# A change to a kernel

A Trainium2 kernel in raw Bass. Each change is traced through the code before it is run; then its result is given, and at the end why.

## The inputs

From the reference program:

~~~python
kernel_name = 'mk_xattn_seq_d1_seqx_r2_4e2fd5'
_drawn_inputs = setup_inputs
def setup_inputs(seed: int=0):
    np.random.seed(seed)
    _w = jnp.asarray
    def _rec_inputs():
        import jax
        import jax.numpy as jnp
        _rk = jax.random.key(seed)
        x = 7.22e-05 + 1 * jax.random.normal(jax.random.fold_in(_rk, 1), (32, 512, 512), jnp.float32)
        _lenS = 512 - jax.random.randint(jax.random.fold_in(_rk, 7), (32,), 0, max(1, 512 // 4) + 1, jnp.int32)
        _lenS2 = 512 - jax.random.randint(jax.random.fold_in(_rk, 8), (32,), 0, max(1, 512 // 4) + 1, jnp.int32)
        _ctx_1024P = jax.random.normal(jax.random.fold_in(_rk, 11), (32, 16, 512), jnp.float32)
        _ctx_1024c = jax.random.dirichlet(jax.random.fold_in(_rk, 511), 0.3 * jnp.ones((16,), jnp.float32), (32, 512))
        _ctx_1024t = jnp.einsum('bsk,bkd->bsd', _ctx_1024c, _ctx_1024P)
        _ctx_1024t = _ctx_1024t * jax.lax.rsqrt(jnp.mean(jnp.square(_ctx_1024t)) + 1e-12) * 0.953939
        ctx_1024 = 4.13588e-05 + 0.999923 * (_ctx_1024t + 0.3 * jax.random.normal(jax.random.fold_in(_rk, 611), (32, 512, 512), jnp.float32))
        return (x, ctx_1024)
    x, ctx_1024 = _rec_inputs()
    def _L0_xattn_setup():
        import jax, jax.numpy as jnp
        import numpy as np
        NH = 16
        key = jax.random.key(seed)
        ks = jax.random.split(key, 5)
        B, N, D = (4, 1024, 512)
        return {'tgt': jax.random.normal(ks[0], (B, N, D), dtype=jnp.float32), 'memory': jax.random.normal(ks[1], (B, N, D), dtype=jnp.float32), 'Wq': jax.random.normal(ks[2], (D, D), dtype=jnp.float32) * (1.0 / np.sqrt(D)), 'Wk': jax.random.normal(ks[3], (D, D), dtype=jnp.float32) * (1.0 / np.sqrt(D)), 'Wv': jax.random.normal(ks[4], (D, D), dtype=jnp.float32) * (1.0 / np.sqrt(D))}
    _L0_xattn_all = _L0_xattn_setup()
    _L0_xattn_in = {k: v for k, v in _L0_xattn_all.items() if k in ('Wq', 'Wk', 'Wv')}
    del _L0_xattn_all
    return {'x': x, 'ctx_1024': ctx_1024, 'L0_xattn_Wq': _L0_xattn_in['Wq'], 'L0_xattn_Wk': _L0_xattn_in['Wk'], 'L0_xattn_Wv': _L0_xattn_in['Wv']}
def setup_inputs(seed=0):
    import zlib
    import numpy as np
    out = dict(_drawn_inputs(seed))
    spreads = {}
    factors = {}
    for name, (base, spread) in spreads.items():
        noise = np.random.default_rng([zlib.crc32(name.encode()), seed]).standard_normal(out[name].shape)
        drawn = base * np.exp(spread * noise) if base else spread * noise
        out[name] = jnp.asarray(drawn.astype(out[name].dtype))
    for name, factor in factors.items():
        out[name] = (out[name] * factor).astype(out[name].dtype)
    return out
~~~

## The kernel

This version passes the check below. Lines that stand in the diff are not repeated here, as marked.

~~~python
from contextlib import ExitStack
import concourse.bass as bass
from concourse import mybir
F32 = mybir.dt.float32
F32R = mybir.dt.float32r
ALU = mybir.AluOpType
ACT = mybir.ActivationFunctionType
AX_X = mybir.AxisListType.X
P = 128
# ... lines 10 to 314 stand in the diff
                dve.wait_ge(exp_ready, j * HEADS + (g + 1) * HPG)
                cols = slice(g * HPG, (g + 1) * HPG)
                nc.vector.reciprocal(recip[:, cols], row_sum[:, cols]).then_inc(recip_ready, 1)
            def copy_att_t(j, g):
                dve.wait_ge(att_t_summed, j * HG + g + 1)
                nc.vector.tensor_copy(att_t[:, g, :], att_t_ps[:, g, :]).then_inc(att_t_ready, 1)
# ... lines 321 to 358 stand in the diff
    import concourse.bacc as _bacc
    from concourse import mybir as _mybir
    from concourse.bass_utils import run_bass_kernel_spmd as _run
    nc = _bacc.Bacc("TRN2", target_bir_lowering=False, num_devices=1)
    arrays, args = {}, []
    for name in _INS:
        a = _np.ascontiguousarray(inputs[name])
        arrays[f"in_{name}_dram"] = a
        args.append(nc.dram_tensor(f"in_{name}_dram", a.shape, _mybir.dt.from_np(a.dtype), kind="ExternalInput").ap())
    shape = arrays["in_x_dram"].shape
    out = nc.dram_tensor("out_0_dram", shape, _mybir.dt.float32, kind="ExternalOutput").ap()
    cross_attention_add(nc, *args, out)
    r = _run(nc, [arrays], core_ids=[0])
    return r.results[0]["out_0_dram"]
~~~

## The check

Each version is built for the chip and then run in the instruction-level simulator with its race detector on. The run must end, and the outputs must be finite and agree with the reference within bounds. A version can fail by a data race, a semaphore race, a deadlock, NaN or inf, wrong values, a read of memory that it has not written, or a refusal by the build. The simulator fills memory that was never written with NaN and refuses most reads of bytes that still belong to an earlier tile. The race detector takes semaphore waits and drains, with what follows from them, as order. Queue order serves between TensorE's matmuls and transposes, except in the row-tile case below; on another engine it does not order a compute instruction's write after an earlier compute instruction's read, whatever the distance. It also counts as data races, when nothing orders them, two engines on one PSUM bank and 32-partition quadrant, reads included; two matmuls from different row tiles of one tiling mode into one bank and quadrant; and two Pool instructions in which different Q7 cores both read or both write the same 16 partitions, the cores being counted from each operand's start partition. A wait on an engine's compute instruction covers its earlier compute instructions. Most reads of SBUF or PSUM bytes last written under another tensor's name are refused, padding included.

## Change 1, to the kernel above

~~~diff
--- before.py
+++ after.py
@@ -10,305 +10,463 @@
 HEADS = 16
 DK = 32
 HPG = P // DK
-BPG = 4
+BPS = 2
+ROWS = 2
 def cross_attention_add(nc, x, ctx, wq, wk, wv, out):
     B, N, D = x.shape
     T = N // P
     C = D // P
     HG = HEADS // HPG
-    AHEAD = 3
-    MAX_AHEAD = 3
-    S_BANKS = AHEAD + 1
-    PT_SLOTS = HPG + 2
-    Q_SLOTS = 2 * HPG
+    GROUPS = B // BPS
+    SLOTS = GROUPS + 1
+    PAIR = 2
+    PAIRS = HEADS // PAIR
+    S_BANKS = 4
+    PT_BANK, BACK_BANK, ATT_T_BANK = 4, 6, 7
+    PT_SLOTS = 6
     WARM_UP = 13
     SCALE = float(DK) ** -0.5
     HI, LO = 0, 1
     PASSES = ((HI, HI), (HI, LO), (LO, HI))
-    COPIES = 8
-    BPC = B // COPIES
+    POOL_GROUPS = (1, 3, 5, 7, 10, 12, 14)
+    DVE_GROUPS = (0, 2, 4, 6, 8, 9, 11, 13, 15)
+    WHOLE_POOL_GROUPS = (2, 5, 8, 11, 14)
+    WHOLE_DVE_GROUPS = (0, 1, 3, 4, 6, 7, 9, 10, 12, 13, 15)
+    LAST_HALF = T // ROWS - 1
     assert T == 4 and C == 4 and HG == 4 and N == 512 and D == HEADS * DK
-    x0_rows = x[0].rearrange("(j p) d -> p j d", p=P)
-    x_whole = x.rearrange("(s b) (u n) d -> s b u (n d)", s=COPIES, u=16)
-    out_whole = out.rearrange("(s b) (u n) d -> s b u (n d)", s=COPIES, u=16)
-    out_rows = out.rearrange("b (j p) d -> p j b d", p=P)
+    x_rows = x.rearrange("b (j p r) d -> p j b r d", p=P, r=ROWS)
+    out_rows = out.rearrange("b (j p r) d -> p j b r d", p=P, r=ROWS)
     with ExitStack() as stack:
         def sb(name, shape, dtype=F32, where=stack):
             return where.enter_context(nc.sbuf_tensor(name, shape, dtype))
         def sem(name):
             return stack.enter_context(nc.semaphore(name))
-        x0_raw = sb("x0_raw", [P, T, D])
-        ctx_raw = sb("ctx_raw", [P, T, D])
-        wq_raw = sb("wq_raw", [P, C, D])
-        wk_raw = sb("wk_raw", [P, C, D])
-        wv_raw = sb("wv_raw", [P, C, D])
-        x0_t = sb("x0_t", [P, C, 2, N], F32R)
-        wk_t = sb("wk_t", [P, C, 2, D], F32R)
-        w_t = sb("w_t", [P, C, 2, D], F32R)
-        ctx_t = sb("ctx_t", [P, C, 2, N], F32R)
+        WQ_RAW, WK_RAW, CTX_RAW, WV_RAW, WK_T, CTX_T, WV_T = 7, 8, 9, 10, 11, 13, 15
+        with ExitStack() as early:
+            sb("low_slots", [P, WQ_RAW, BPS, ROWS, D], where=early)
+            wq_raw = sb("wq_raw", [P, C, D], where=early)
+            wk_raw = sb("wk_raw", [P, C, D], where=early)
+            ctx_raw = sb("ctx_raw", [P, T, D], where=early)
+            wv_raw = sb("wv_raw", [P, C, D], where=early)
+            wk_t = sb("wk_t", [P, C, 2, D], F32R, where=early)
+            ctx_t = sb("ctx_t", [P, C, 2, N], F32R, where=early)
+            wv_t = sb("wv_t", [P, C, 2, D], F32R, where=early)
+        slots = sb("slots", [P, SLOTS, BPS, ROWS, D])
+        ident = sb("ident", [P, P])
+        x0_q = sb("x0_q", [P, 2, C, 2, P], F32R)
+        q_raw = sb("q_raw", [P, D])
+        wq_t = sb("wq_t", [P, C, 2, D], F32R)
+        k_t = sb("k_t", [P, HG, 2, N], F32R)
+        v = sb("v", [P, T, D])
         probs = sb("probs", [P, 2, N])
         probs_t = sb("probs_t", [P, PT_SLOTS, T, P])
-        ident = sb("ident", [P, P])
-        q_t = sb("q_t", [P, HG, N])
-        q_diag = sb("q_diag", [P, 2, Q_SLOTS, P], F32R)
-        k_t = sb("k_t", [P, HG, 2, N], F32R)
-        v = sb("v", [P, T, D])
         att_t = sb("att_t", [P, HG, P])
-        att = sb("att", [P, T, D])
+        att = sb("att", [P, D])
         neg_max = sb("neg_max", [P, HEADS])
         row_sum = sb("row_sum", [P, HEADS])
         recip = sb("recip", [P, HEADS])
+        last_att = slots[:, 0, 0, :, :].rearrange("p r d -> p (r d)")
         bank = stack.enter_context(nc.psum_tensor("bank", [P, 8, 512], F32))
-        PT_BANK, ATT_T_BANK, ATT_BANK = S_BANKS, S_BANKS + 2, S_BANKS + 3
         att_t_ps = bank[:, ATT_T_BANK, :].rearrange("p (g n) -> p g n", g=HG)
-        att_ps = bank[:, ATT_BANK, :]
-        ctx_loaded, wk_loaded, x0_loaded, wq_loaded, wv_loaded = (
-            sem(n) for n in ("ctx_loaded", "wk_loaded", "x0_left_loaded", "wq_first_loaded", "wv_loaded"))
-        wq_rest_loaded, x0_right_loaded = sem("wq_rest_loaded"), sem("x0_right_loaded")
-        copied = [sem(f"copied{s}") for s in range(COPIES)]
-        accumulated = sem("accumulated")
-        ident_ready, q_zeroed = sem("ident_ready"), sem("q_zeroed")
+        x0_loaded, wk_loaded, ctx_loaded, wv_loaded = (
+            sem(n) for n in ("x0_loaded", "wk_loaded", "ctx_loaded", "wv_loaded"))
+        wq_loaded = [sem("wq_first_loaded"), sem("wq_rest_loaded")]
+        loaded = [[sem(f"loaded{J}_{g}") for g in range(GROUPS)] for J in range(T // ROWS)]
+        added = [sem(f"added{g}") for g in range(GROUPS)]
+        stored = [sem(f"stored{g}") for g in range(GROUPS)]
+        ident_ready = sem("ident_ready")
         bank_filled, dve_evacuated, act_evacuated = sem("bank_filled"), sem("dve_evacuated"), sem("act_evacuated")
-        values_begun = sem("values_begun")
-        q_hi_ready, q_lo_ready = sem("q_hi_ready"), sem("q_lo_ready")
         scores_ready, max_ready, exp_ready = sem("scores_ready"), sem("max_ready"), sem("exp_ready")
         transposed, probs_t_ready = sem("transposed"), sem("probs_t_ready")
         att_t_summed, att_t_ready = sem("att_t_summed"), sem("att_t_ready")
-        att_back, recip_ready, att_ready = sem("att_back"), sem("recip_ready"), sem("att_ready")
-        STEPS = (["warm up", "wq_t", "wq_t", "x0_t", "x0_t", "x0_t", "x0_t", "queries", "wq_t", "queries", "wq_t"]
-                 + ["wk_t", "wk_t", "queries", "wk_t", "wk_t", "ctx_t", "queries", "ctx_t", "ctx_t", "ctx_t"]
-                 + ["keys", "wv_t", "wv_t", "keys", "wv_t", "wv_t", "keys", "lay out queries", "keys"]
-                 + ["begin values", "first scores", "values", "values", "values", "values"])
-        VALUES_BANK = S_BANKS
-        EVACUATION = {"queries": "act", "values": "dve"}
-        jobs, job_bank, jobs_of, steps = [], [], {}, []
-        for what in STEPS:
-            if what in ("warm up", "lay out queries", "begin values", "first scores"):
-                steps.append(what)
-            else:
-                i = len(jobs_of.setdefault(what, []))
-                jobs_of[what].append(len(jobs))
-                steps.append(len(jobs))
-                job_bank.append(VALUES_BANK + i if what == "values" else len(jobs) % 8)
-                jobs.append((what, i, EVACUATION.get(what, "split")))
-        last_job = {what: numbers[-1] + 1 for what, numbers in jobs_of.items()}
-        OPERANDS = {"queries": ("x0_t", "wq_t"), "keys": ("ctx_t", "wk_t"), "values": ("ctx_t", "wv_t")}
-        by_act = [how in ("split", "act") for *_, how in jobs]
-        by_dve = [how in ("split", "dve") for *_, how in jobs]
-        def emptied(eng, n):
-            eng.wait_ge(act_evacuated, sum(by_act[:n]))
-            eng.wait_ge(dve_evacuated, sum(by_dve[:n]))
-        def job_dest(n):
-            kind, i, how = jobs[n]
-            if how == "split":
-                to = {"wq_t": w_t, "x0_t": x0_t, "wk_t": wk_t, "ctx_t": ctx_t, "wv_t": w_t, "keys": k_t}[kind]
-                if kind in ("wq_t", "wk_t"):
-                    return to[:, :, HI, i * P:(i + 1) * P], to[:, :, LO, i * P:(i + 1) * P]
-                return to[:, i, HI, :], to[:, i, LO, :]
-            return q_t[:, i, :] if kind == "queries" else v[:, i, :]
-        def as_dest(ps, dest):
-            return ps.rearrange("p (c n) -> p c n", n=P) if len(dest.shape) == 3 else ps
-        def laid_out_at(more):
-            return [h for h in range(HPG // 2, HEADS, HPG) if h + Q_SLOTS < HEADS or more]
+        att_back, recip_ready, att_ready, att_ps_ready = (
+            sem("att_back"), sem("recip_ready"), sem("att_ready"), sem("att_ps_ready"))
+        JOBS = [("x0_t", 0, 0), ("wq_t", 0, 1), ("wq_t", 1, 2), ("wq_t", 2, 3), ("wq_t", 3, 4), ("q", 0, 5),
+                ("wk_t", 0, 6), ("ctx_t", 0, 7), ("q_t", 0, 0), ("ctx_t", 1, 1), ("ctx_t", 2, 2), ("ctx_t", 3, 3),
+                ("k_t", 0, 4), ("wk_t", 1, 5), ("k_t", 1, 6), ("wk_t", 2, 7), ("wk_t", 3, 4), ("wv_t", 0, 5),
+                ("k_t", 2, 6), ("wv_t", 1, 7), ("wv_t", 2, 7), ("k_t", 3, 6), ("wv_t", 3, 7),
+                ("x0_t", 1, 6), ("v", 0, 7), ("v", 1, 6), ("v", 2, 7), ("v", 3, 6),
+                ("q", 1, 6), ("q_t", 1, 0)]
+        for j in range(2, T):
+            JOBS += [("x0_t", j, 0), ("q", j, 1), ("q_t", j, 2)]
+        number = {(what, i): n for n, (what, i, _) in enumerate(JOBS)}
+        BY_ACT = [what != "v" for what, *_ in JOBS]
+        BY_DVE = [what != "q" for what, *_ in JOBS]
+        def job_bank(what, i):
+            return bank[:, JOBS[number[what, i]][-1], :]
+        def dest(what, i, half):
+            if what in ("x0_t", "q_t"):
+                return x0_q[:, i % 2, :, half, :]
+            if what in ("wq_t", "wk_t"):
+                return {"wq_t": wq_t, "wk_t": wk_t}[what][:, :, half, i * P:(i + 1) * P]
+            return {"ctx_t": ctx_t, "wv_t": wv_t, "k_t": k_t}[what][:, i, half, :]
+        def as_dest(ps, to):
+            return ps.rearrange("p (c n) -> p c n", n=P) if len(to.shape) == 3 else ps
+        def emptied(eng, what, i):
+            n = number[what, i] + 1
+            eng.wait_ge(act_evacuated, sum(BY_ACT[:n]))
+            eng.wait_ge(dve_evacuated, sum(BY_DVE[:n]))
+        def scores_through(j, h):
+            return h // HPG + 1 if j == 0 else HG + (j - 1) * PAIRS + h // PAIR + 1
+        def slot_of(J, g):
+            return g if J == 0 else (g - 1) % SLOTS
+        def rows_of(J, g, r):
+            return slots[:, slot_of(J, g), :, r, :]
         block = stack.enter_context(nc.Block())
         @block.sync
         def _(sp):
+            def load(J, g):
+                sp.dma_start(slots[:, slot_of(J, g), :, :, :], x_rows[:, J, 2 * g:2 * g + 2, :, :]).then_inc(
+                    loaded[J][g], 16)
+            def store_row(r, g):
+                sp.wait_ge(added[g], r + 1)
+                sp.dma_start(out_rows[:, 0, 2 * g:2 * g + 2, r, :], rows_of(0, g, r)).then_inc(stored[g], 16)
+            def store_slot(g):
+                sp.wait_ge(added[g], ROWS + 1)
+                sp.dma_start(out_rows[:, LAST_HALF, 2 * g:2 * g + 2, :, :],
+                             slots[:, slot_of(LAST_HALF, g), :, :, :]).then_inc(stored[g], 16)
+            def reload(g):
+                sp.wait_ge(stored[slot_of(LAST_HALF, g)], ROWS * 16)
+                load(LAST_HALF, g)
             wq_rows = wq.rearrange("(t p) d -> p t d", p=P)
-            sp.dma_start(wq_raw[:, 0:2, :], wq_rows[:, 0:2, :]).then_inc(wq_loaded, 16)
-            for cols, loads in ((slice(0, D // 2), x0_loaded), (slice(D // 2, D), x0_right_loaded)):
-                sp.dma_start(x0_raw[:, :, cols], x0_rows[:, :, cols]).then_inc(loads, 16)
-            sp.dma_start(wq_raw[:, 2:, :], wq_rows[:, 2:, :]).then_inc(wq_rest_loaded, 16)
-            for rows, to, loads in ((wk, wk_raw, wk_loaded), (ctx[0], ctx_raw, ctx_loaded), (wv, wv_raw, wv_loaded)):
-                sp.dma_start(to[:, :, :], rows.rearrange("(t p) d -> p t d", p=P)).then_inc(loads, 16)
-            for s in range(COPIES):
-                for b in range(BPC):
-                    sp.dma_start(out_whole[s, b, :, :], x_whole[s, b, :, :]).then_inc(copied[s], 16)
-            sp.wait_ge(accumulated, T * COPIES * 16)
+            sp.dma_start(slots[:, 0, 0, :, :], x_rows[:, 0, 0, :, :]).then_inc(x0_loaded, 16)
+            sp.dma_start(wq_raw[:, 0:2, :], wq_rows[:, 0:2, :]).then_inc(wq_loaded[0], 16)
+            sp.dma_start(wq_raw[:, 2:, :], wq_rows[:, 2:, :]).then_inc(wq_loaded[1], 16)
+            sp.dma_start(wk_raw[:, :, :], wk.rearrange("(t p) d -> p t d", p=P)).then_inc(wk_loaded, 16)
+            sp.dma_start(ctx_raw[:, :, :], ctx[0].rearrange("(p t) d -> p t d", p=P)).then_inc(ctx_loaded, 16)
+            sp.dma_start(wv_raw[:, :, :], wv.rearrange("(t p) d -> p t d", p=P)).then_inc(wv_loaded, 16)
+            sp.dma_start(slots[:, 0, 1, :, :], x_rows[:, 0, 1, :, :]).then_inc(loaded[0][0], 16)
+            for g in range(1, GROUPS):
+                if g == WQ_RAW:
+                    sp.wait_ge(bank_filled, number["wq_t", C - 1] + 1)
+                if g == WK_RAW:
+                    sp.wait_ge(bank_filled, number["wk_t", C - 1] + 1)
+                if g == WV_RAW:
+                    sp.wait_ge(bank_filled, number["wv_t", C - 1] + 1)
+                if g == WK_T:
+                    sp.wait_ge(bank_filled, number["k_t", HG - 1] + 1)
+                if g == CTX_T:
+                    sp.wait_ge(bank_filled, number["v", T - 1] + 1)
+                load(0, g)
+            load(LAST_HALF, 0)
+            LAG = 3
+            for g in range(GROUPS):
+                store_row(0, g)
+            for g in range(GROUPS):
+                store_row(1, g)
+                if g >= LAG:
+                    reload(g - LAG + 1)
+            for g in range(GROUPS - LAG + 1, GROUPS):
+                reload(g)
+            for g in range(GROUPS):
+                store_slot(g)
+            for g in range(GROUPS):
+                sp.wait_ge(stored[g], (ROWS + 1) * 16)
         @block.gpsimd
         def _(pool):
             nc.gpsimd.memset(ident[:, :], 0.0).then_inc(ident_ready, 1)
             pool.wait_ge(ident_ready, 1)
             nc.gpsimd.affine_select(out=ident[:, :], in_=ident[:, :], compare_op=ALU.not_equal, fill=1.0, base=0,
                                     pattern=[[-1, P]], channel_multiplier=1).then_inc(ident_ready, 1)
-            nc.gpsimd.memset(q_diag[:, :, :, :].bitcast(F32), 0.0).then_inc(q_zeroed, 1)
-            for j in range(T):
-                pool.wait_ge(att_ready, j + 1)
-                for s in range(COPIES):
-                    pool.wait_ge(copied[s], BPC * 16)
-                    pool.dma_start(out_rows[:, j, s * BPC:(s + 1) * BPC, :],
-                                   att[:, j, :].unsqueeze(1).to_broadcast([P, BPC, D]),
-                                   accum_op=ALU.add).then_inc(accumulated, 16)
+            for r in range(ROWS):
+                pool.wait_ge(att_ready, r + 1)
+                for g in POOL_GROUPS:
+                    pool.wait_ge(loaded[0][g], 16)
+                    xs = rows_of(0, g, r)
+                    nc.gpsimd.tensor_tensor(xs, xs, att[:, :].unsqueeze(1).to_broadcast([P, BPS, D]),
+                                            ALU.add).then_inc(added[g], 1)
+            pool.wait_ge(att_ready, T)
+            for g in WHOLE_POOL_GROUPS:
+                pool.wait_ge(loaded[LAST_HALF][g], 16)
+                xs = slots[:, slot_of(LAST_HALF, g), :, :, :].rearrange("p b r d -> p b (r d)")
+                nc.gpsimd.tensor_tensor(xs, xs, last_att.unsqueeze(1).to_broadcast([P, BPS, ROWS * D]),
+                                        ALU.add).then_inc(added[g], 1)
         @block.tensor
         def _(pe):
             mm = nc.tensor.matmul
-            inputs = {("wq_t", 0): wq_loaded, ("wq_t", 2): wq_rest_loaded, ("x0_t", 0): x0_loaded,
-                      ("x0_t", C // 2): x0_right_loaded, ("wk_t", 0): wk_loaded, ("ctx_t", 0): ctx_loaded,
-                      ("wv_t", 0): wv_loaded}
-            raws = {"wq_t": wq_raw, "x0_t": x0_raw, "wk_t": wk_raw, "ctx_t": ctx_raw, "wv_t": wv_raw}
-            def bank_free(n):
-                users = [m + 1 for m in range(n) if job_bank[m] == job_bank[n]]
+            raws = {"wq_t": wq_raw, "wk_t": wk_raw, "ctx_t": ctx_raw, "wv_t": wv_raw}
+            def bank_free(what, i):
+                n = number[what, i]
+                users = [m for m in range(n) if JOBS[m][-1] == JOBS[n][-1]]
                 if users:
-                    emptied(pe, users[-1])
-            def products(n, chunks):
-                kind, i, _ = jobs[n]
-                if 0 in chunks:
-                    bank_free(n)
-                tile = slice(i * P, (i + 1) * P)
-                for c in chunks:
-                    a_job, b_job = (jobs_of[operand] for operand in OPERANDS[kind])
-                    b_job = b_job[c if kind == "values" else i]
-                    if i == 0 or c == 0:
-                        emptied(pe, max(a_job[c], b_job) + 1)
+                    emptied(pe, *JOBS[users[-1]][:2])
+            def turn(what, i):
+                ps = job_bank(what, i)
+                bank_free(what, i)
+                for m in range(C):
+                    if what == "x0_t":
+                        raw = slots[:, slot_of(i // ROWS, 0), 0, i % ROWS, m * P:(m + 1) * P]
+                    elif what == "q_t":
+                        raw = q_raw[:, m * P:(m + 1) * P]
+                    elif what in ("wq_t", "wk_t"):
+                        raw = raws[what][:, i, m * P:(m + 1) * P]
+                    else:
+                        raw = raws[what][:, m, i * P:(i + 1) * P]
+                    last = nc.tensor.transpose(ps[:, m * P:(m + 1) * P], raw, ident[:, :])
+                last.then_inc(bank_filled, 1)
+            def query_chunk(j, c):
+                if c == 0:
+                    bank_free("q", j)
+                    emptied(pe, "x0_t", j)
+                    if j == 0:
+                        emptied(pe, "wq_t", C - 1)
+                for a, b in PASSES:
+                    last = mm(job_bank("q", j), x0_q[:, j % 2, c, a, :], wq_t[:, c, b, :],
+                              start=(c == 0 and (a, b) == PASSES[0]), stop=(c == C - 1 and (a, b) == PASSES[-1]))
+                if c == C - 1:
+                    last.then_inc(bank_filled, 1)
+            def queries(j):
+                for c in range(C):
+                    query_chunk(j, c)
+            def turn_queries(j):
+                pe.wait_ge(act_evacuated, sum(BY_ACT[:number["q", j] + 1]))
+                turn("q_t", j)
+            def keys(g):
+                bank_free("k_t", g)
+                emptied(pe, "wk_t", g)
+                for c in range(C):
+                    if g == 0:
+                        emptied(pe, "ctx_t", c)
                     for a, b in PASSES:
-                        left, right = {"queries": (w_t[:, c, a, tile], x0_t[:, c, b, :]),
-                                       "keys": (wk_t[:, c, a, tile], ctx_t[:, c, b, :]),
-                                       "values": (ctx_t[:, c, a, tile], w_t[:, c, b, :])}[kind]
-                        last = mm(bank[:, job_bank[n], :], left, right,
+                        last = mm(job_bank("k_t", g), wk_t[:, c, a, g * P:(g + 1) * P], ctx_t[:, c, b, :],
                                   start=(c == 0 and (a, b) == PASSES[0]), stop=(c == C - 1 and (a, b) == PASSES[-1]))
-                return last
-            def project(n):
-                kind, i, _ = jobs[n]
-                ps = bank[:, job_bank[n], :]
-                if (kind, i) in inputs:
-                    pe.wait_ge(inputs[kind, i], 16)
-                if kind in raws:
-                    bank_free(n)
-                    for m in range(T):
-                        t, c = (i, m) if kind in ("wq_t", "wk_t") else (m, i)
-                        last = nc.tensor.transpose(ps[:, m * P:(m + 1) * P], raws[kind][:, t, c * P:(c + 1) * P], ident[:, :])
-                else:
-                    last = products(n, range(C // 2 if kind == "values" else 0, C))
                 last.then_inc(bank_filled, 1)
-            def scores(j, h):
-                g = h // HPG
-                if h % HPG == 0:
-                    pe.wait_ge(q_lo_ready, j * HG + g + 1)
+            def values(t):
+                bank_free("v", t)
+                for c in range(C):
+                    if t == 0:
+                        emptied(pe, "wv_t", c)
+                    for a, b in PASSES:
+                        last = mm(job_bank("v", t), ctx_t[:, c, a, t * P:(t + 1) * P], wv_t[:, c, b, :],
+                                  start=(c == 0 and (a, b) == PASSES[0]), stop=(c == C - 1 and (a, b) == PASSES[-1]))
+                last.then_inc(bank_filled, 1)
+            def scores(j, heads_at_once):
                 for a, b in PASSES:
-                    last = mm(bank[:, h % S_BANKS, :], q_diag[:, a, h % Q_SLOTS, :], k_t[:, g, b, :],
-                              start=((a, b) == PASSES[0]), stop=((a, b) == PASSES[-1]))
+                    for h in heads_at_once:
+                        g, rows = h // HPG, slice(h % HPG * DK, (h % HPG + 1) * DK)
+                        last = mm(bank[:, h % S_BANKS, :], x0_q[rows, j % 2, g, a, :], k_t[rows, g, b, :],
+                                  start=((a, b) == PASSES[0]), stop=((a, b) == PASSES[-1]))
                 last.then_inc(scores_ready, 1)
+            def score_group(g):
+                emptied(pe, "k_t", g)
+                if g > 0:
+                    pe.wait_ge(exp_ready, g * HPG)
+                scores(0, range(g * HPG, (g + 1) * HPG))
+            def score_pair(j, pair):
+                pe.wait_ge(exp_ready, j * HEADS + pair * PAIR - PAIR)
+                scores(j, range(pair * PAIR, (pair + 1) * PAIR))
+            def turn_probs(j, h):
+                pe.wait_ge(exp_ready, j * HEADS + h + 1)
+                if j * HEADS + h >= 2:
+                    pe.wait_ge(probs_t_ready, j * HEADS + h - 1)
+                for t in range(T):
+                    last = nc.tensor.transpose(bank[:, PT_BANK + h % 2, t * P:(t + 1) * P],
+                                               probs[:, h % 2, t * P:(t + 1) * P], ident[:, :])
+                last.then_inc(transposed, 1)
             def weigh_values(j, g):
                 pe.wait_ge(probs_t_ready, j * HEADS + (g + 1) * HPG)
-                if isinstance(j, int) and j == 0 and g == 0:
-                    emptied(pe, len(jobs))
-                else:
+                if j * HG + g > 0:
                     pe.wait_ge(att_t_ready, j * HG + g)
                 for t in range(T):
                     for i in range(HPG):
                         h = g * HPG + i
                         last = mm(att_t_ps[i * DK:(i + 1) * DK, g, :], v[:, t, h * DK:(h + 1) * DK],
-                                  probs_t[:, h % PT_SLOTS, t, :], start=(t == 0), stop=(t == T - 1),
+                                  probs_t[:, (j * HEADS + h) % PT_SLOTS, t, :], start=(t == 0), stop=(t == T - 1),
                                   tile_position=(0, i * DK))
                 last.then_inc(att_t_summed, 1)
             def turn_back(j):
                 pe.wait_ge(att_t_ready, (j + 1) * HG)
-                if not (isinstance(j, int) and j == 0):
-                    pe.wait_ge(att_ready, j)
+                if 0 < j < T - 1:
+                    pe.wait_ge(added[DVE_GROUPS[-1]], j)
                 for g in range(HG):
-                    last = nc.tensor.transpose(att_ps[:, g * P:(g + 1) * P], att_t[:, g, :], ident[:, :])
+                    last = nc.tensor.transpose(bank[:, ATT_T_BANK if j == T - 1 else BACK_BANK, g * P:(g + 1) * P],
+                                               att_t[:, g, :], ident[:, :])
                 last.then_inc(att_back, 1)
-            def heads(j, more):
-                for h in range(HEADS):
-                    pe.wait_ge(exp_ready, j * HEADS + h + 1)
-                    for t in range(T):
-                        last = nc.tensor.transpose(bank[:, PT_BANK + h % 2, t * P:(t + 1) * P],
-                                                   probs[:, h % 2, t * P:(t + 1) * P], ident[:, :])
-                    last.then_inc(transposed, 1)
-                    if h + AHEAD < HEADS:
-                        scores(j, h + AHEAD)
-                    elif more:
-                        scores(j + 1, h + AHEAD - HEADS)
-                    if h % HPG == 0 and h > 0:
-                        weigh_values(j, h // HPG - 1)
+            def heads(j):
+                for pair in range(PAIRS):
+                    for h in range(pair * PAIR, (pair + 1) * PAIR):
+                        turn_probs(j, h)
+                    if pair % 2 == 0 and pair > 0:
+                        weigh_values(j, pair // 2 - 1)
+                    if pair + 2 < PAIRS:
+                        score_pair(j, pair + 2)
                 weigh_values(j, HG - 1)
             pe.wait_ge(ident_ready, 2)
-            for what in steps:
-                if what == "warm up":
-                    for _ in range(WARM_UP):
-                        nc.tensor.transpose(bank[:, 7, 0:P], ident[:, :], ident[:, :])
-                elif what == "begin values":
-                    for n in jobs_of["values"]:
-                        last = products(n, range(C // 2))
-                    last.then_inc(values_begun, 1)
-                elif what == "first scores":
-                    emptied(pe, last_job["keys"])
-                    for h in range(AHEAD):
-                        scores(0, h)
-                elif isinstance(what, int):
-                    project(what)
-            emptied(pe, jobs_of["values"][1] + 1)
-            heads(0, True)
+            for _ in range(WARM_UP):
+                nc.tensor.transpose(bank[:, 7, 0:P], ident[:, :], ident[:, :])
+            pe.wait_ge(x0_loaded, 16)
+            turn("x0_t", 0)
+            for i in range(C):
+                if i % 2 == 0:
+                    pe.wait_ge(wq_loaded[i // 2], 16)
+                turn("wq_t", i)
+            queries(0)
+            pe.wait_ge(wk_loaded, 16)
+            turn("wk_t", 0)
+            pe.wait_ge(ctx_loaded, 16)
+            turn("ctx_t", 0)
+            turn_queries(0)
+            for c in range(1, C):
+                turn("ctx_t", c)
+            keys(0)
+            turn("wk_t", 1)
+            keys(1)
+            turn("wk_t", 2)
+            emptied(pe, "ctx_t", C - 1)
+            score_group(0)
+            turn("wk_t", 3)
+            pe.wait_ge(wv_loaded, 16)
+            turn("wv_t", 0)
+            keys(2)
+            turn("wv_t", 1)
+            emptied(pe, "wk_t", 3)
+            turn_probs(0, 0)
+            emptied(pe, "wv_t", 0)
+            turn_probs(0, 1)
+            turn("wv_t", 2)
+            keys(3)
+            turn("wv_t", 3)
+            turn_probs(0, 2)
+            turn_probs(0, 3)
+            score_group(1)
+            pe.wait_ge(x0_loaded, 16)
+            turn("x0_t", 1)
+            values(0)
+            turn_probs(0, 4)
+            turn_probs(0, 5)
+            values(1)
+            values(2)
+            turn_probs(0, 6)
+            turn_probs(0, 7)
+            score_group(2)
+            values(3)
+            emptied(pe, "v", T - 1)
+            weigh_values(0, 0)
+            query_chunk(1, 0)
+            turn_probs(0, 8)
+            turn_probs(0, 9)
+            query_chunk(1, 1)
+            weigh_values(0, 1)
+            turn_probs(0, 10)
+            turn_probs(0, 11)
+            score_group(3)
+            query_chunk(1, 2)
+            query_chunk(1, 3)
+            turn_probs(0, 12)
+            turn_probs(0, 13)
+            weigh_values(0, 2)
+            turn_probs(0, 14)
+            turn_probs(0, 15)
+            turn_queries(1)
+            weigh_values(0, 3)
             turn_back(0)
-            with pe.Fori(1, T - 1) as j:
-                heads(j, True)
+            emptied(pe, "q_t", 1)
+            score_pair(1, 0)
+            score_pair(1, 1)
+            heads(1)
+            turn_back(1)
+            for j in range(2, T):
+                if j == 2:
+                    pe.wait_ge(loaded[LAST_HALF][0], 16)
+                turn("x0_t", j)
+                queries(j)
+                turn_queries(j)
+                emptied(pe, "q_t", j)
+                score_pair(j, 0)
+                score_pair(j, 1)
+                heads(j)
                 turn_back(j)
-            heads(T - 1, False)
-            turn_back(T - 1)
         @block.scalar
         def _(act):
-            def empty(n):
-                if by_act[n]:
-                    act.wait_ge(bank_filled, n + 1)
-                    ps = bank[:, job_bank[n], :]
-                    if jobs[n][0] == "queries":
-                        nc.scalar.mul(job_dest(n), ps, SCALE).then_inc(act_evacuated, 1)
-                    else:
-                        high, _ = job_dest(n)
-                        nc.scalar.copy(high, as_dest(ps, high)).then_inc(act_evacuated, 1)
-            def query_high(j, g):
-                for i in range(HPG):
-                    rows = slice(i * DK, (i + 1) * DK)
-                    last = nc.scalar.copy(q_diag[rows, HI, (g * HPG + i) % Q_SLOTS, :], q_t[rows, g, bass.ds(j * P, P)])
-                last.then_inc(q_hi_ready, 1)
+            def empty(what, i):
+                act.wait_ge(bank_filled, number[what, i] + 1)
+                ps = job_bank(what, i)
+                if what == "q":
+                    nc.scalar.mul(q_raw[:, :], ps, SCALE).then_inc(act_evacuated, 1)
+                else:
+                    high = dest(what, i, HI)
+                    nc.scalar.copy(high, as_dest(ps, high)).then_inc(act_evacuated, 1)
+            def exponent(j, h):
+                act.wait_ge(max_ready, j * HEADS + h + 1)
+                if j * HEADS + h >= 2:
+                    act.wait_ge(transposed, j * HEADS + h - 1)
+                nc.scalar.activation(probs[:, h % 2, :], bank[:, h % S_BANKS, :], ACT.Exp, bias=neg_max[:, h:h + 1],
+                                     scale=1.0, accum_out=row_sum[:, h:h + 1]).then_inc(exp_ready, 1)
             def copy_transposed(j, h):
                 act.wait_ge(transposed, j * HEADS + h + 1)
-                nc.scalar.copy(probs_t[:, h % PT_SLOTS, :, :],
+                before = j * HEADS + h - PT_SLOTS
+                if before >= 0:
+                    act.wait_ge(att_t_summed, before // HPG + 1)
+                nc.scalar.copy(probs_t[:, (j * HEADS + h) % PT_SLOTS, :, :],
                                bank[:, PT_BANK + h % 2, :].rearrange("p (t n) -> p t n", t=T)).then_inc(probs_t_ready, 1)
-            def heads(j, more):
+            def heads(j):
                 for h in range(HEADS):
-                    act.wait_ge(max_ready, j * HEADS + h + 1)
-                    nc.scalar.activation(probs[:, h % 2, :], bank[:, h % S_BANKS, :], ACT.Exp, bias=neg_max[:, h:h + 1],
-                                         scale=1.0, accum_out=row_sum[:, h:h + 1]).then_inc(exp_ready, 1)
+                    exponent(j, h)
                     if h > 0:
                         copy_transposed(j, h - 1)
-                    if h in laid_out_at(more):
-                        g = (h + Q_SLOTS) // HPG
-                        act.wait_ge(scores_ready, j * HEADS + (g - 1) * HPG)
-                        query_high(j + g // HG, g % HG)
                 copy_transposed(j, HEADS - 1)
-            for what in steps:
-                if what == "lay out queries":
-                    act.wait_ge(q_zeroed, 1)
-                    act.wait_ge(act_evacuated, sum(by_act[:last_job["queries"]]))
-                    for g in range(Q_SLOTS // HPG):
-                        query_high(0, g)
-                elif isinstance(what, int):
-                    empty(what)
-            with act.Fori(0, T - 1) as j:
-                heads(j, True)
-            heads(T - 1, False)
+            for what, i, _ in JOBS[:number["wv_t", 0] + 1]:
+                empty(what, i)
+            exponent(0, 0)
+            exponent(0, 1)
+            empty("k_t", 2)
+            empty("wv_t", 1)
+            copy_transposed(0, 0)
+            exponent(0, 2)
+            copy_transposed(0, 1)
+            empty("wv_t", 2)
+            exponent(0, 3)
+            empty("k_t", 3)
+            empty("wv_t", 3)
+            copy_transposed(0, 2)
+            copy_transposed(0, 3)
+            empty("x0_t", 1)
+            exponent(0, 4)
+            exponent(0, 5)
+            copy_transposed(0, 4)
+            exponent(0, 6)
+            copy_transposed(0, 5)
+            exponent(0, 7)
+            exponent(0, 8)
+            exponent(0, 9)
+            copy_transposed(0, 6)
+            copy_transposed(0, 7)
+            exponent(0, 10)
+            copy_transposed(0, 8)
+            exponent(0, 11)
+            copy_transposed(0, 9)
+            copy_transposed(0, 10)
+            exponent(0, 12)
+            copy_transposed(0, 11)
+            exponent(0, 13)
+            empty("q", 1)
+            copy_transposed(0, 12)
+            exponent(0, 14)
+            copy_transposed(0, 13)
+            exponent(0, 15)
+            copy_transposed(0, 14)
+            copy_transposed(0, 15)
+            empty("q_t", 1)
+            heads(1)
+            for j in range(2, T):
+                empty("x0_t", j)
+                empty("q", j)
+                empty("q_t", j)
+                heads(j)
         @block.vector
         def _(dve):
-            def empty(n):
-                if by_dve[n]:
-                    ps = bank[:, job_bank[n], :]
-                    if jobs[n][-1] == "split":
-                        high, low = job_dest(n)
-                        dve.wait_ge(act_evacuated, sum(by_act[:n + 1]))
-                        nc.vector.tensor_tensor(low, as_dest(ps, low), high.bitcast(F32),
-                                                ALU.subtract).then_inc(dve_evacuated, 1)
-                    else:
-                        dve.wait_ge(bank_filled, n + 1)
-                        nc.vector.tensor_copy(job_dest(n), ps).then_inc(dve_evacuated, 1)
-            def query_low(j, g):
-                dve.wait_ge(q_hi_ready, j * HG + g + 1)
-                for i in range(HPG):
-                    rows, slot = slice(i * DK, (i + 1) * DK), (g * HPG + i) % Q_SLOTS
-                    last = nc.vector.tensor_tensor(q_diag[rows, LO, slot, :], q_t[rows, g, bass.ds(j * P, P)],
-                                                   q_diag[rows, HI, slot, :].bitcast(F32), ALU.subtract)
-                last.then_inc(q_lo_ready, 1)
+            def empty(what, i):
+                ps = job_bank(what, i)
+                if what == "v":
+                    dve.wait_ge(bank_filled, number[what, i] + 1)
+                    nc.vector.tensor_copy(v[:, i, :], ps).then_inc(dve_evacuated, 1)
+                else:
+                    high, low = dest(what, i, HI), dest(what, i, LO)
+                    dve.wait_ge(act_evacuated, sum(BY_ACT[:number[what, i] + 1]))
+                    nc.vector.tensor_tensor(low, as_dest(ps, low), high.bitcast(F32),
+                                            ALU.subtract).then_inc(dve_evacuated, 1)
             def head_max(j, h):
-                dve.wait_ge(scores_ready, j * HEADS + h + 1)
+                dve.wait_ge(scores_ready, scores_through(j, h))
                 nc.vector.tensor_reduce(neg_max[:, h:h + 1], bank[:, h % S_BANKS, :], AX_X, ALU.max,
                                         negate=True).then_inc(max_ready, 1)
             def invert_sums(j, g):
@@ -321,38 +479,86 @@
             def normalize(j):
                 dve.wait_ge(att_back, j + 1)
                 dve.wait_ge(recip_ready, (j + 1) * HG)
-                back = att_ps.rearrange("p (h d) -> p h d", d=DK)
+                if j == 1:
+                    dve.wait_ge(added[POOL_GROUPS[-1]], 1)
+                to = att[:, :] if j < ROWS else last_att[:, (j - ROWS) * D:(j - ROWS + 1) * D]
+                back = bank[:, ATT_T_BANK if j == T - 1 else BACK_BANK, :].rearrange("p (h d) -> p h d", d=DK)
                 inverse = recip[:, :].unsqueeze(2).to_broadcast([P, HEADS, DK])
-                nc.vector.tensor_tensor(att[:, j, :].rearrange("p (h d) -> p h d", d=DK), back, inverse,
+                nc.vector.tensor_tensor(to.rearrange("p (h d) -> p h d", d=DK), back, inverse,
                                         ALU.mult).then_inc(att_ready, 1)
-            def heads(j, more):
-                for h in range(MAX_AHEAD, HEADS):
+                nc.vector.tensor_tensor(back, back, inverse, ALU.mult).then_inc(att_ps_ready, 1)
+            def add(r, g):
+                dve.wait_ge(att_ps_ready, r + 1)
+                dve.wait_ge(loaded[0][g], 16)
+                if g == 0:
+                    dve.wait_ge(x0_loaded, 16)
+                xs = rows_of(0, g, r)
+                nc.vector.tensor_tensor(xs, xs, bank[:, BACK_BANK, :].unsqueeze(1).to_broadcast([P, BPS, D]),
+                                        ALU.add).then_inc(added[g], 1)
+            def add_whole(g):
+                dve.wait_ge(att_ps_ready, T)
+                dve.wait_ge(loaded[LAST_HALF][g], 16)
+                xs = slots[:, slot_of(LAST_HALF, g), :, :, :].rearrange("p b r d -> p b (r d)")
+                back = bank[:, BACK_BANK:ATT_T_BANK + 1, :].rearrange("p r d -> p (r d)")
+                nc.vector.tensor_tensor(xs, xs, back.unsqueeze(1).to_broadcast([P, BPS, ROWS * D]),
+                                        ALU.add).then_inc(added[g], 1)
+            def heads(j, adds):
+                for h in range(HEADS):
+                    if adds:
+                        add(j - 1, adds.pop(0))
+                    if h % HPG == 0 and h >= 2 * HPG:
+                        copy_att_t(j, h // HPG - 2)
                     head_max(j, h)
                     if h % HPG == 2 and h > HPG:
                         invert_sums(j, h // HPG - 1)
-                    if (h - AHEAD) % HPG == 0 and h > AHEAD:
-                        copy_att_t(j, (h - AHEAD) // HPG - 1)
-                    if h - AHEAD in laid_out_at(more):
-                        g = (h - AHEAD + Q_SLOTS) // HPG
-                        query_low(j + g // HG, g % HG)
+                copy_att_t(j, HG - 2)
                 invert_sums(j, HG - 1)
-                if more:
-                    for h in range(MAX_AHEAD):
-                        head_max(j + 1, h)
-                    query_low(j + 1, Q_SLOTS // HPG - 1)
                 copy_att_t(j, HG - 1)
-            for what in steps:
-                if what == "lay out queries":
-                    for g in range(Q_SLOTS // HPG):
-                        query_low(0, g)
-                elif what == "first scores":
-                    for h in range(MAX_AHEAD):
-                        head_max(0, h)
-                elif isinstance(what, int):
-                    empty(what)
-            for j in range(T):
-                heads(j, j + 1 < T)
-                normalize(j)
+            for what, i, _ in JOBS[:number["wk_t", 2] + 1]:
+                if what != "q":
+                    empty(what, i)
+            for h in range(HPG):
+                head_max(0, h)
+            for what, i, _ in JOBS[number["wk_t", 3]:number["wv_t", 3] + 1]:
+                empty(what, i)
+            for h in range(HPG, 2 * HPG):
+                head_max(0, h)
+            empty("x0_t", 1)
+            empty("v", 0)
+            empty("v", 1)
+            empty("v", 2)
+            for h in range(2 * HPG, 3 * HPG):
+                head_max(0, h)
+            empty("v", 3)
+            invert_sums(0, 0)
+            copy_att_t(0, 0)
+            invert_sums(0, 1)
+            copy_att_t(0, 1)
+            for h in range(3 * HPG, HEADS):
+                head_max(0, h)
+            invert_sums(0, 2)
+            copy_att_t(0, 2)
+            invert_sums(0, 3)
+            copy_att_t(0, 3)
+            empty("q_t", 1)
+            normalize(0)
+            add(0, DVE_GROUPS[0])
+            heads(1, list(DVE_GROUPS[1:]))
+            normalize(1)
+            add(1, DVE_GROUPS[0])
+            add(1, DVE_GROUPS[1])
+            empty("x0_t", 2)
+            add(1, DVE_GROUPS[2])
+            add(1, DVE_GROUPS[3])
+            empty("q_t", 2)
+            heads(2, list(DVE_GROUPS[4:]))
+            normalize(2)
+            empty("x0_t", 3)
+            empty("q_t", 3)
+            heads(3, [])
+            normalize(3)
+            for g in WHOLE_DVE_GROUPS:
+                add_whole(g)
 _INS = ["x", "ctx_1024", "L0_xattn_Wq", "L0_xattn_Wk", "L0_xattn_Wv"]
 def kernel(**inputs):
     import numpy as _np
~~~

### Trace

1. Hunks in order.
- Constants: `BPS = 2`, `ROWS = 2`, `GROUPS = 16`, `SLOTS = 17`, `PT_SLOTS = 6`, Pool and DVE group lists.
- Views: `x_rows` and `out_rows` become `(j p r)` with two halves.
- SBUF: an `early` stack allocates and frees raws and `wk_t`, `ctx_t`, `wv_t`; `slots` covers their bytes; `last_att` is a view of `slots[:, 0, 0]`.
- Semaphores: `loaded[J][g]`, `added[g]`, `stored[g]`, `att_ps_ready`.
- JOBS: 36 numbered uses of PSUM banks 0 to 7.
- SP loads, stores and reloads slots. Pool and DVE add attention in SBUF.
- PE scores use K=32 row slices, and `weigh_values` rotates six slots. ACT and DVE orders are rewritten.
- `normalize` gains a second, in-place instruction. `add` and `add_whole` are new.

2. Space. A slot is 2*2*512*4 = 8192 bytes, so 17 are 139264. Then ident 512, x0_q 8192, q_raw 2048, wq_t 16384, k_t 16384, v 8192, probs 4096, probs_t 12288, att_t 2048, att 2048, three statistics 192. The total is 211648, against about 208 KiB. By this sum it fits, with about 1,200 bytes spare.

3. Do early tensors fall where the loads assume? low_slots covers slots 0-6; wq_raw 7, wk_raw 8, ctx_raw 9, wv_raw 10, wk_t 11-12, ctx_t 13-14, wv_t 15-16. `load(0, 7)` follows the last `wq_t` transpose, and load 8 follows `wk_t` 3 (job 16), which is later than `ctx_t` 3 (job 11), freeing slot 9. Load 10 follows job 22, load 11 follows job 21 (`k_t` 3), load 13 follows job 27 (`v` 3). Every early reader is done by then.

4. Are the 36 jobs issued in list order, as `bank_filled` demands? PE issues x0_t 0, wq 0-3, q 0, wk 0, ctx 0, q_t 0, ctx 1-3, k 0, wk 1, k 1, wk 2, wk 3, wv 0, k 2, wv 1, wv 2, k 3, wv 3, x0_t 1, v 0-3, q 1, q_t 1. That is the list. In the j loop each iteration issues x0_t, q, q_t, again in order.

5. Could the hand-written ACT order hang in the middle? `exponent(0, 8)` needs score group 2, which PE issues after `turn_probs(0, 7)`. That needs `exp_ready` 8 and `probs_t_ready` 6, and ACT has by then issued `copy_transposed(0, 5)`. `copy_transposed(0, 6)` needs `att_t_summed` 1, from `weigh_values(0, 0)`, ahead of `turn_probs(0, 8)`. `copy_transposed(0, 10)` needs 2, from `weigh_values(0, 1)`, ahead of head 10. Near the end, `turn_probs(0, 15)` needs `probs_t_ready` 14, which copy 13 supplies. No cycle appears there.

6. Scores: head h uses row tile h%4 and bank h%4, so two row tiles of this mode never meet in one bank. Pair p waits `exp_ready` at j*16+2p-2, so the former heads 2p-4 and 2p-3 are done; for j=1, p=0 the value is 14, which covers heads 12 and 13. `scores_through(1, 0)` = 5, the first pair increment after four groups. The operands start at partitions 0, 32, 64 or 96, legal row-tile positions by the Trainium skill's TensorE page. The builder's derivation of `tile_position` is not printed.

7. Values: `ctx_raw` now holds row 4p+t in tile t, but keys and values share that permutation, so the softmax sum is unchanged. x tile j = 2J+r holds rows 256J+2p+r, and the adds use the same r.

8. `normalize(0)`. Its first instruction reads `back` (bank 6), writes `att` and increments `att_ready`. Directly behind it stands `nc.vector.tensor_tensor(back, back, inverse, ALU.mult)`, which writes bank 6. Does anything order that write after the first read? Both are on DVE, with no `dve.wait_ge(att_ready, ...)` and no drain between them. The stated check gives DVE queue order no force for a write after an earlier read. No other engine's chain can enter between two adjacent instructions. This pair is therefore unordered, in all four calls.

9. Where does `last_att` live, and who else owns it? `last_att = slots[:, 0, 0, :, :]` is b=0 of slot 0, 1024 floats. `slot_of(1, g)` is `(g - 1) % SLOTS`: g=0 gives 16, g=1 gives 0, g=2 gives 1, g=15 gives 14. Slot 15 is the one unused in the last half, while slot 0 holds group 1.

10. Timing on slot 0. SP runs `reload(1)` at g=3 of the second store loop, after `stored[0]` reaches 32, and DMA writes slot 0. `normalize(2)` writes `last_att[:, 0:512]` after waiting only `att_back` 3, `recip_ready` 12 and its own queue. The chain behind `att_back` has PE waiting `loaded[LAST_HALF][0]`, which is the slot 16 load, not `loaded[1][1]`. Nothing in it waits `stored[0]` or group 1's load. Thus DVE's write and the DMA's write are unordered, and so are DVE's write and the row stores that read slot 0.

11. Later, `add_whole(1)` writes all of slot 0 once `att_ps_ready` is 4 and `loaded[1][1]` is 16. Pool reads `last_att` after `att_ready` 4 in groups 2, 5, 8, 11 and 14. No wait joins them, so this is a further cross-engine race. Even in a lucky order, group 1's x rows for batch 2 are either replaced by attention or replace it, so values would also be wrong.

12. Other overlaps: `normalize(1)` overwriting `att` waits `added[14]` at 1, covering Pool's r=0 reads. `turn_back(1)` and `turn_back(2)` wait `added[15]` at 1 and 2, covering DVE's reads of bank 6. The last `turn_back` uses bank 7, leaving tile 2's result in bank 6. `stored[g]` is waited at 32 and 48, full counts of 16 per DMA. These hold.

13. Weighing. Nothing printed shows a build refusal or a deadlock. Two faults remain: the adjacent read and write of bank 6 in `normalize(0)`, unordered on every schedule and met first; then `last_att` lying on slot 0, which group 1 reloads. Both are unordered accesses to the same memory, which the detector should report before any comparison of values. The forecast is a data race.

Verdict before the run: it fails with a data race (chance of passing: 4 in 100).

### Result

The version failed with a data race.

~~~text
RaceCondition: Single-core race (core 0)
WRITE(slots) without proper synchronization with prior op READ(slots) that updates stored0 to 16, but this WRITE only waited on stored0 >= 0. The prior op is SDMA packets on HWDGE queue of SP (qSPDynamicHW) engines 0,1,2,3,4,5,6,7,8,9,10,11,12,13,14,15 (#23 on engine 0).
Prior Instruction I-81 :  SP DMACopy wait:S[added0]>=1 out=[dt.float32@out_0_dram_set:[[1024, 128], [262144, 2], [1, 512]]] in=[dt.float32@slots_set:[[34816, 128], [1024, 2], [1, 512]]] queue=qSPDynamicHW mode=Copy oob_is_err=True cce_op=AluOpType.bypass single_packet=False ant_dge_precooked=True  update:S[stored0]+=16
Current Instruction I-2275 : DVE TensorTensor wait:S[recip_ready]>=12 out=[dt.float32@slots_set:[[34816, 128], [1, 512]]] in=[dt.float32@bank_set+3072:[[4096, 128], [1, 512]], dt.float32@recip_set:[[16, 128], [1, 16], [0, 32]]] op=AluOpType.mult  update:S[att_ready]++1
~~~

## Trying a fix

Steps 9 and 10: I-2275 is `normalize(2)` (`recip_ready` 12), I-81 `store_row(0, 0)`, awaited at `stored0` 0. `last_att` needs the slot idle in the last half, 15, and a wait for both its row stores. Step 8's bank 6 write also needs a wait.

~~~diff
--- before.py
+++ after.py
@@ -66,5 +66,5 @@
         row_sum = sb("row_sum", [P, HEADS])
         recip = sb("recip", [P, HEADS])
-        last_att = slots[:, 0, 0, :, :].rearrange("p r d -> p (r d)")
+        last_att = slots[:, GROUPS - 1, 0, :, :].rearrange("p r d -> p (r d)")
         bank = stack.enter_context(nc.psum_tensor("bank", [P, 8, 512], F32))
         att_t_ps = bank[:, ATT_T_BANK, :].rearrange("p (g n) -> p g n", g=HG)
@@ -482,4 +482,6 @@
                 if j == 1:
                     dve.wait_ge(added[POOL_GROUPS[-1]], 1)
+                if j == ROWS:
+                    dve.wait_ge(stored[GROUPS - 1], ROWS * 16)
                 to = att[:, :] if j < ROWS else last_att[:, (j - ROWS) * D:(j - ROWS + 1) * D]
                 back = bank[:, ATT_T_BANK if j == T - 1 else BACK_BANK, :].rearrange("p (h d) -> p h d", d=DK)
@@ -487,4 +489,5 @@
                 nc.vector.tensor_tensor(to.rearrange("p (h d) -> p h d", d=DK), back, inverse,
                                         ALU.mult).then_inc(att_ready, 1)
+                dve.wait_ge(att_ready, j + 1)
                 nc.vector.tensor_tensor(back, back, inverse, ALU.mult).then_inc(att_ps_ready, 1)
             def add(r, g):
~~~

No reload targets slot 15, and `stored[15]` at 32 covers both its row stores. Those need only `added[15]` at 2, which DVE supplies inside `heads(2)`, so the new wait closes no cycle; the third store follows it. `att_ready` now orders the bank 6 overwrite. No space is added. Faults the first one hid, in values or in the rewritten order, are the remaining risk. Chance of passing: 82 in 100.

The patched version passed the check.

The pass confirms that slot 15 with a full `stored[15]` wait cures the fault; no chip ran it. The forecast's "need only `added[15]` at 2" is false: the second row store also queues behind the earlier stores and `reload(1)` to `reload(12)`, none of which waits for `normalize(2)`. The cause's "also needs a wait" is unproven, since bank 6 drew no report, so that wait adds more order than shown necessary. `normalize(2)` gives up running ahead of slot 15's row stores.

## Why change 1 failed

The deciding rule is the message's: an engine's write over bytes that an earlier SP DMA reads needs a wait that leads back to that DMA's completion. The Trainium skill's DMA page likewise accepts only the full count. Before the change `att` was its own tensor with a row per tile.

A chip would be harmed (not run): even with that store finished, `reload(1)` fills the same bytes, so attention and group 1's x for batch 2 overwrite each other.

The trace in hindsight. Steps 9 and 10 hold the reported pair, but step 13 put another fault first.

Step 8, "This pair is therefore unordered, in all four calls", and step 13, "unordered on every schedule and met first": the failing run had issued the bank 6 pairs of `normalize(0)` and `normalize(1)` before it stopped in `normalize(2)`, and reported neither. So the pair was not met first; why it drew no report is not printed. The patched version adds a wait there, so its pass does not test the claim.

Recounted and right: 211648 bytes, 36 jobs, the slot map, the ACT and PE counts. The patched version lacks the faults of steps 10 and 11. Its pass also settles step 6's doubt about the unprinted derivation of `tile_position`.

To carry over. When a buffer becomes a view of a recycled slot, list every DMA and instruction that reads or writes that slot over its whole life. For each one that conflicts with an access through the view, find a wait that puts the later of the two after the completion of the earlier; where the earlier is a DMA, waiting for less than its full completion count does not.
